# A change to a kernel

A Trainium2 kernel in Tile for eight cores. Each change is traced through the code before it is run; then its result is given, and at the end why.

## The inputs

From the reference program:

~~~python
kernel_name = 'mk_flamingo_gated_d1_seqx_r8_166864'
~~~

The reference program's inputs, by name, type and shape, before any split over the cores:

~~~text
x: bfloat16 [8, 128, 256]
ctx_2048: bfloat16 [8, 128, 256]
g_xattn: bfloat16 [1]
g_ffn: bfloat16 [1]
L0_ffn_wg_router: bfloat16 [32, 256]
L0_ffn_w_gate: bfloat16 [32, 256, 176]
L0_ffn_w_up: bfloat16 [32, 256, 176]
L0_ffn_w_down: bfloat16 [32, 176, 256]
L0_ffn_ws_gate: bfloat16 [256, 352]
L0_ffn_ws_up: bfloat16 [256, 352]
L0_ffn_ws_down: bfloat16 [352, 256]
~~~

## The kernel

This version passes the check below.

~~~python
from contextlib import ExitStack
import numpy as np
import ml_dtypes
from concourse import mybir
import concourse.bass as bass
ALL = ("core_a", "core_b", "hbm")
F32 = mybir.dt.float32
F32R = mybir.dt.float32r
BF = mybir.dt.bfloat16
ACT = mybir.ActivationFunctionType
OP = mybir.AluOpType
AX = mybir.AxisListType
GROUPS = [list(range(8))]
P = 128
NF = 6
F_TOT = 748
F_SIZE = [128] * 5 + [108]
BIG = 3.0e38
PART = ((0, 0, 64), (1, 0, 32), (1, 32, 16), (1, 48, 16))
PIECE = ((0, 0, 32), (0, 32, 32), (1, 0, 32), (2, 0, 16), (3, 0, 16))
def input_shard_spec():
    return {
        "x": (ALL, None, None),
        "ctx_2048": (ALL, None, None),
        "L0_ffn_w_gate": (ALL, None, None),
        "L0_ffn_w_up": (ALL, None, None),
        "L0_ffn_w_down": (ALL, None, None),
        "L0_ffn_ws_gate": (None, ALL),
        "L0_ffn_ws_up": (None, ALL),
        "L0_ffn_ws_down": (ALL, None),
    }
def _order():
    p = np.arange(P)
    i, j, v = p // 64, (p % 64) // 16, p % 16
    return 32 * j + 16 * i + v
def _const_early():
    c = np.zeros((P, 258), np.float32)
    p = np.arange(P)
    c[:, 0:128] = np.eye(P)
    c[:, 128:256] = (p[:, None] // 16) == (p[None, :] // 16)
    c[:, 256] = (p % 32) < 16
    c[:, 257] = (p % 32) >= 16
    return c.astype(ml_dtypes.bfloat16)
def _const_late():
    o = _order()
    c = np.zeros((P, 256), np.float32)
    c[:, 0:128] = -((o[:, None] >= o[None, :]).astype(np.float32))
    for f in range(4):
        c[32 * f, 128:256] = 1.0
    return c.astype(ml_dtypes.bfloat16)
def kernel(tc, ins, outs):
    nc = tc.nc
    out = outs[0]
    ce_dram = nc.inline_tensor(_const_early(), name="const_early")
    cl_dram = nc.inline_tensor(_const_late(), name="const_late")
    with (
        tc.tile_pool(name="sb", bufs=1) as sb,
        tc.tile_pool(name="wk", bufs=4) as wk,
        tc.tile_pool(name="ps", bufs=1, space=bass.MemoryType.PSUM) as ps,
        tc.tile_pool(name="dr", bufs=1, space=bass.MemoryType.DRAM) as dr,
        tc.manual_schedule(engines={mybir.EngineType.PE, mybir.EngineType.DVE, mybir.EngineType.Activation}),
        ExitStack() as stack,
    ):
        turn = [0]
        def bank(name, dtype=F32, at=None):
            if at is None:
                at = turn[0] % 8
            turn[0] = at + 1
            return ps.tile([P, 512] if dtype == F32 else [P, 1024], dtype, name=name, tag=f"b{at}", bufs=1)
        x_sb = sb.tile([P, 256], BF, name="x_sb")
        c_sb = sb.tile([P, 256], BF, name="c_sb")
        ce = sb.tile([P, 258], BF, name="ce")
        cl = sb.tile([P, 256], BF, name="cl")
        g_sb = sb.tile([P, 2], BF, name="g_sb")
        wr_sb = sb.tile([32, 256], BF, name="wr_sb")
        wg = sb.tile([P, 2, NF * P], BF, name="wg")
        wu = sb.tile([P, 2, NF * P], BF, name="wu")
        wd = sb.tile([P, NF, 256], BF, name="wd")
        nc.sync.dma_start(out=x_sb[:], in_=ins["x"][0])
        nc.sync.dma_start(out=c_sb[:], in_=ins["ctx_2048"][0])
        nc.sync.dma_start(out=ce[:], in_=ce_dram[:, :])
        nc.scalar.preload_act_table_set("abs_reciprocal_sqrt_and_small")
        for i, nm in enumerate(("g_xattn", "g_ffn")):
            nc.sync.dma_start(
                out=g_sb[:, i : i + 1],
                in_=ins[nm][:].unsqueeze(0).to_broadcast([P, 1]),
            )
        nc.sync.dma_start(out=wr_sb[:], in_=ins["L0_ffn_wg_router"][:, :])
        for wt, nm, ws in ((wg, "L0_ffn_w_gate", "L0_ffn_ws_gate"), (wu, "L0_ffn_w_up", "L0_ffn_ws_up")):
            src = ins[nm].rearrange("e (d p) f -> d p e f", p=P)
            for d in range(2):
                nc.sync.dma_start(
                    out=wt[:, d, 0:512].rearrange("p (e f) -> p e f", e=4), in_=src[d][:, :, 0:128]
                )
                for h in range(2):
                    nc.sync.dma_start(
                        out=wt[:, d, 512 + 128 * h : 608 + 128 * h].rearrange("p (e f) -> p e f", e=2),
                        in_=src[d][:, 2 * h : 2 * h + 2, 128:176],
                    )
            shared = ins[ws].rearrange("(d p) f -> p d f", p=P)
            nc.sync.dma_start(out=wt[:, :, 608:640], in_=shared[:, :, 0:32])
            nc.sync.dma_start(out=wt[:, :, 736:748], in_=shared[:, :, 32:44])
        nc.sync.dma_start(out=cl[:], in_=cl_dram[:, :])
        wdn = ins["L0_ffn_w_down"]
        nc.sync.dma_start(out=wd[:, 0:4, :], in_=wdn[:, 0:128, :].rearrange("e p d -> p e d"))
        for e in range(2):
            nc.sync.dma_start(
                out=wd[48 * e : 48 * e + 48, 4:6, :],
                in_=wdn[:, 128:176, :].rearrange("(h e) p d -> e p h d", h=2)[e],
            )
        nc.sync.dma_start(out=wd[96:128, 4, :], in_=ins["L0_ffn_ws_down"][0:32, :])
        nc.sync.dma_start(out=wd[96:108, 5, :], in_=ins["L0_ffn_ws_down"][32:44, :])
        ident = ce[:, 0:128]
        blk = ce[:, 128:256]
        par = [ce[:, 256:257], ce[:, 257:258]]
        uneg = cl[:, 0:128]
        sel = cl[:, 128:256]
        ones = sb.tile([P, 256], BF, name="ones")
        mones = sb.tile([P, P], BF, name="mones")
        floor = sb.tile([P, 1], F32, name="floor")
        eps = sb.tile([P, 1], F32, name="eps")
        mhalf = sb.tile([P, 1], F32, name="mhalf")
        onesd = sb.tile([P, P], F32R, name="onesd")
        onesr = sb.tile([P, P], F32R, name="onesr")
        onesf = sb.tile([P, P], F32, name="onesf")
        identf = sb.tile([P, P], F32R, name="identf")
        vT = sb.tile([P, 2, 8, 17], BF, name="vT")
        lt = sb.tile([P, 34], F32, name="lt")
        scan0 = sb.tile([P, 4, 8], BF, name="scan0")
        negm = [sb.tile([P, 2, 2, 32], BF, name=f"negm{u}") for u in range(4)]
        w5w = sb.tile([P, 8, 4, 32], BF, name="w5w")
        nc.vector.memset(ones[:], 1.0)
        nc.vector.memset(floor[:], 1e-26)
        nc.vector.memset(eps[:], 1e-5)
        nc.vector.memset(mones[:], -1.0)
        nc.gpsimd.memset(mhalf[:], -0.5)
        for u in range(4):
            nc.vector.memset(negm[u][:], 0.0)
        nc.gpsimd.memset(onesf[:], 1.0)
        nc.gpsimd.tensor_scalar(out=onesd[:], in0=onesf[:], scalar1=1.0 / 256.0, scalar2=None, op0=OP.mult)
        nc.gpsimd.tensor_copy(out=onesr[:], in_=onesf[:])
        nc.gpsimd.memset(vT[:, :, :, 16:17], 1.0)
        nc.gpsimd.memset(lt[:, 32:34], BIG)
        nc.gpsimd.memset(w5w[:], 0.0)
        nc.gpsimd.memset(scan0[:], 1.0)
        nc.gpsimd.memset(scan0[:, :, 0:1], 0.0)
        nc.gpsimd.tensor_copy(out=identf[:], in_=ident)
        xa = [sb.tile([P, 2, 8, n], BF, name=f"xa{i}") for i, n in enumerate((32, 32, 64))]
        wa = sb.tile([P, 8, 2, 4], BF, name="wa")
        yr = [sb.tile([P, 2, 8, PART[k][2]], BF, name=f"yr{k}") for k in range(4)]
        go = [sb.tile([m // 2, 16, 256], BF, name=f"go{k}") for k, (_, _, m) in enumerate(PIECE)]
        shared = xa + [wa] + yr + go
        cc = stack.enter_context(
            tc.collective(replica_groups=GROUPS, shared_outs=[t[:] for t in shared], sems=len(shared))
        )
        sem_of = {id(t): s for t, s in zip(shared, cc.sems)}
        def send(dst, src, **kw):
            n = cc.remote_dma_broadcast_einops(dst[:], src, remote_sem=sem_of[id(dst)], **kw)
            cc.wait_inc(sem_of[id(dst)], n, acquire=[dst[:]])
        st = sb.tile([P, 6], F32, name="st")
        mv = sb.tile([P, 2], F32, name="mv")
        ve = sb.tile([P, 1], F32, name="ve")
        r2 = sb.tile([P, 1], F32, name="r2")
        blkr = sb.tile([P, P], BF, name="blkr")
        cm = sb.tile([P, 2, 256], BF, name="cm")
        km = sb.tile([P, 2, 256], BF, name="km")
        ksq = sb.tile([P, 256], BF, name="ksq")
        qsq = sb.tile([P, 256], BF, name="qsq")
        rstd = sb.tile([P, 1], F32, name="rstd")
        rk = sb.tile([P, 256], BF, name="rk")
        rq = sb.tile([P, 256], BF, name="rq")
        q_sb = sb.tile([P, 256], BF, name="q_sb")
        qn = sb.tile([P, 256], BF, name="qn")
        th = sb.tile([P, 2], F32, name="th")
        xT = sb.tile([P, 2, 2, 64], BF, name="xT")
        kss = bank("kss", at=0)
        qss = bank("qss", at=1)
        tp = bank("tp", BF, at=3)
        def warm(n, t):
            for _ in range(n):
                nc.tensor.matmul(out=t[:, 576:1024].bitcast(F32), lhsT=ones[:, 0:128], rhs=ones[:, 0:224], start=True, stop=True)
        def warm_t(n, t, q=ident):
            for k in range(n):
                nc.tensor.transpose(out=t[:, 128 * (k % 2) : 128 + 128 * (k % 2)], in_=ones[:, 0:128], identity=q)
        def warm_f(n, t):
            for k in range(n):
                nc.tensor.matmul(out=t[:, 0:256], lhsT=ones[:, 0:128], rhs=ones[:], start=True, stop=True)
        warm(13, tp)
        nc.vector.bn_stats(out=st[:], in_=x_sb[:])
        nc.vector.bn_aggr(out=mv[:], in_=st[:])
        nc.scalar.activation(out=ksq[:], in_=c_sb[:], func=ACT.Square)
        nc.vector.tensor_scalar_add(out=ve[:], in0=mv[:, 1:2], scalar1=1e-5)
        nc.tensor.matmul(out=kss[:, 0:256], lhsT=blk, rhs=ksq[:], start=True, stop=True)
        nc.scalar.activation(out=qsq[:], in_=x_sb[:], func=ACT.Square, scale=-1.0, bias=mv[:, 0:1])
        nc.vector.reciprocal(out=r2[:], in_=ve[:])
        nc.vector.tensor_scalar_mul(out=blkr[:], in0=blk, scalar1=r2[:])
        nc.scalar.activation(out=rstd[:], in_=mv[:, 1:2], func=ACT.Abs_reciprocal_sqrt, bias=eps[:])
        for i in range(2):
            nc.vector.tensor_scalar_mul(out=cm[:, i, :], in0=c_sb[:], scalar1=par[i])
        nc.scalar.activation(out=rk[:], in_=kss[:, 0:256], func=ACT.Abs_reciprocal_sqrt, bias=floor[:])
        nc.tensor.matmul(out=qss[:, 0:256], lhsT=blkr[:], rhs=qsq[:], start=True, stop=True)
        nc.vector.tensor_scalar(
            out=q_sb[:], in0=x_sb[:], scalar1=mv[:, 0:1], scalar2=rstd[:], op0=OP.subtract, op1=OP.mult
        )
        for h in (slice(0, 128), slice(128, 256)):
            nc.scalar.activation(out=rq[:, h], in_=qss[:, h], func=ACT.Abs_reciprocal_sqrt, bias=floor[:])
        for d in range(2):
            nc.tensor.transpose(out=tp[:, 256 + d * 128 : 256 + (d + 1) * 128], in_=c_sb[:, d * 128 : (d + 1) * 128], identity=ident)
        wrT = sb.tile([P, 2, 33], F32R, name="wrT")
        for d in range(2):
            nc.tensor.transpose(out=tp[:, 512 + d * 32 : 544 + d * 32], in_=wr_sb[:, d * 128 : (d + 1) * 128], identity=ident[0:32, 0:32])
        for d in range(2):
            nc.tensor.transpose(out=tp[:, d * 128 : (d + 1) * 128], in_=x_sb[:, d * 128 : (d + 1) * 128], identity=ident)
        warm(3, tp)
        nc.vector.scalar_tensor_tensor(
            out=km[:, 0, :], in0=rk[:], scalar=1e12, in1=cm[:, 0, :], op0=OP.min, op1=OP.mult
        )
        for h in (slice(0, 128), slice(128, 256)):
            nc.vector.scalar_tensor_tensor(
                out=qn[:, h], in0=rq[:, h], scalar=1e12, in1=q_sb[:, h], op0=OP.min, op1=OP.mult
            )
        nc.vector.scalar_tensor_tensor(
            out=km[:, 1, :], in0=rk[:], scalar=1e12, in1=cm[:, 1, :], op0=OP.min, op1=OP.mult
        )
        nc.scalar.preload_act_table_set("natural_log_exp_and_others")
        for i in range(2):
            nc.vector.tensor_copy(
                out=xT[:, i].rearrange("p d (j v) -> p (d j) v", v=16),
                in_=tp[:, 0:256].rearrange("p (d j i v) -> p (d j) i v", d=2, j=4, i=2)[:, :, i, :],
            )
        nc.vector.tensor_scalar_mul(out=wrT[:, :, 0:32], in0=tp[:, 512:576].rearrange("p (d e) -> p d e", d=2), scalar1=0.5)
        def gate_mm(k, f, at=None, mid=None):
            fs = F_SIZE[f]
            if k == 2:
                pair = [bank("g_ps", at=at[0]), bank("u_ps", at=at[1])]
                outs_ = [p[0:fs, :] for p in pair]
            else:
                b_ps = bank("gu_ps", at=at)
                outs_ = [b_ps[0:fs, 0:256], b_ps[0:fs, 256:512]]
            for w_t, o in zip((wg, wu), outs_):
                for d in range(2):
                    nc.tensor.matmul(
                        out=o,
                        lhsT=w_t[:, d, f * 128 : f * 128 + fs],
                        rhs=xa[k][:, d].rearrange("p r t -> p (r t)"),
                        start=d == 0,
                        stop=d == 1,
                    )
                if mid and o is outs_[0]:
                    mid()
            return outs_
        UNIT = ((0, (0, 1)), (0, (2, 3)), (1, (2, 3)), (1, (0, 1)))
        def score_mm(i, js, banks):
            for qc in range(2):
                for j in js:
                    r = slice(32 * j, 32 * j + 32)
                    nc.tensor.matmul(
                        out=banks[j][:, qc * 256 : (qc + 1) * 256],
                        lhsT=qn[r, qc * 128 : (qc + 1) * 128],
                        rhs=km[r, i, :],
                        start=True,
                        stop=True,
                    )
        def max_direct(u, k, bk):
            nc.vector.tensor_reduce(
                out=negm[u][:, :, k, 0], in_=bk[:].rearrange("p (c k) -> p c k", c=2), axis=AX.X, op=OP.max
            )
        def max_copy(bk):
            sc = wk.tile([P, 512], BF, name="sc")
            nc.scalar.copy(out=sc[:], in_=bk[:])
            return sc
        def max_copied(u, k, qc, sc):
            junk = wk.tile([P, 256], BF, name="junk")
            nc.vector.tensor_scalar(
                out=junk[:], in0=sc[:, qc * 256 : (qc + 1) * 256], scalar1=1.0, scalar2=None,
                op0=OP.mult, op1=OP.max, accum_out=negm[u][:, qc, k, 0:1],
            )
        pbank = {}
        def prob_mm(u, k, at, w=0):
            i, js = UNIT[u]
            r = slice(32 * js[k], 32 * js[k] + 32)
            if (u, k) not in pbank:
                pbank[u, k] = bank("t_ps", at=at)
            warm_f(w, pbank[u, k])
            for kc in range(2):
                nc.tensor.matmul(
                    out=pbank[u, k][:, kc * 256 : (kc + 1) * 256],
                    lhsT=km[r, i, kc * 128 : (kc + 1) * 128],
                    rhs=qn[r, :],
                    start=kc == 0,
                    stop=False,
                )
        def max_t(u, mt_ps):
            for qc in range(2):
                nc.tensor.transpose(
                    out=mt_ps[0:64, qc * 128 : (qc + 1) * 128],
                    in_=negm[u][:, qc].rearrange("p j k -> p (j k)"),
                    identity=ident,
                )
            return mt_ps
        def max_evac(mt_ps):
            mt = wk.tile([64, 256], BF, name="mt")
            nc.vector.tensor_copy(out=mt[:], in_=mt_ps[0:64, 0:256])
            return mt
        def prob_max(u, mt):
            for kc in range(2):
                for k in range(2):
                    r = slice(32 * k, 32 * k + 32)
                    nc.tensor.matmul(
                        out=pbank[u, k][:, kc * 256 : (kc + 1) * 256],
                        lhsT=mones[r, 0:128],
                        rhs=mt[r, :],
                        start=False,
                        stop=kc == 1,
                    )
        def exps(u, ks=range(2)):
            pts = []
            for k in ks:
                pt = wk.tile([P, 2, 256], BF, name="pt", bufs=8)
                nc.scalar.activation(
                    out=pt[:], in_=pbank[u, k][:].rearrange("p (k q) -> p k q", k=2), func=ACT.Exp, scale=5.0
                )
                pts.append(pt)
            return pts
        def values(u, pts, ov):
            i, js = UNIT[u]
            for k, j in enumerate(js):
                for qc in range(2):
                    for kc in range(2):
                        nc.tensor.matmul(
                            out=ov[:, qc, j, :],
                            lhsT=pts[k][:, kc, qc * 128 : (qc + 1) * 128],
                            rhs=vT[:, kc, 2 * j + i, :],
                            start=kc == 0,
                            stop=kc == 1,
                        )
        def value_bank(at):
            o_ps = bank("o_ps", at=at)
            return o_ps[:, 0 : 2 * 4 * 17].rearrange("p (q h v) -> p q h v", q=2, h=4), o_ps
        x1 = sb.tile([P, 2, 2, 2, 64], F32R, name="x1")
        nc.gpsimd.tensor_copy(out=wrT[:, :, 32:33], in_=onesd[:, 0:2].unsqueeze(2))
        def residual(i, j0, nj, ov):
            js = slice(j0, j0 + nj)
            ts = slice(16 * j0, 16 * (j0 + nj))
            rec = wk.tile([P, 2, nj], F32, name=f"rec{nj}")
            nc.vector.reciprocal(out=rec[:], in_=ov[:, :, js, 16])
            yield
            at = wk.tile([P, 2, nj, 16], F32, name=f"at{nj}")
            nc.vector.tensor_tensor(
                out=at[:],
                in0=ov[:, :, js, 0:16],
                in1=rec[:].unsqueeze(3).to_broadcast([P, 2, nj, 16]),
                op=OP.mult,
            )
            yield
            nc.vector.scalar_tensor_tensor(
                out=x1[:, 0, :, i, ts],
                in0=at[:].rearrange("p d j v -> p d (j v)"),
                scalar=th[:, 0:1],
                in1=xT[:, i, :, ts],
                op0=OP.mult,
                op1=OP.add,
            )
            yield
            nc.vector.tensor_mul(out=x1[:, 1, :, i, ts], in0=x1[:, 0, :, i, ts], in1=x1[:, 0, :, i, ts])
        def norm_mm(i, ts, at, na=2):
            n = ts.stop - ts.start
            ms = bank("ms", at=at)
            for d in range(2):
                nc.tensor.matmul(
                    out=ms[:, 0 : na * n].rearrange("p (a t) -> p a t", a=na),
                    lhsT=onesd[:],
                    rhs=x1[:, 0:na, d, i, ts],
                    start=d == 0,
                    stop=d == 1,
                )
            return ms
        def centre(i, ts, ms):
            n = ts.stop - ts.start
            xc = wk.tile([P, 2, n], F32, name=f"xc{n}")
            nc.vector.tensor_tensor(
                out=xc[:],
                in0=x1[:, 0, :, i, ts],
                in1=ms[:, 0:n].unsqueeze(1).to_broadcast([P, 2, n]),
                op=OP.subtract,
            )
            return xc
        def variance(ms):
            m2 = wk.tile([P, 32], F32, name="m2")
            nc.scalar.activation(out=m2[:], in_=ms[:, 0:32], func=ACT.Square)
            var = wk.tile([P, 32], F32, name="var")
            nc.vector.scalar_tensor_tensor(
                out=var[:], in0=ms[:, 32:64], scalar=1e-5, in1=m2[:], op0=OP.add, op1=OP.subtract
            )
            return var
        def rsqrt(var):
            lv = wk.tile([P, 32], F32, name="lv")
            nc.scalar.activation(out=lv[:], in_=var[:], func=ACT.Ln)
            rs = wk.tile([P, 32], F32, name="rs")
            nc.scalar.activation(out=rs[:], in_=lv[:], func=ACT.Exp, scale=-0.5)
            return rs
        def normed(k, xc, rs, n):
            xnb = sb.tile([P, 2, n], BF, name=f"xnb{k}")
            nc.vector.tensor_tensor(
                out=xnb[:], in0=xc[:], in1=rs.unsqueeze(1).to_broadcast([P, 2, n]), op=OP.mult
            )
            send(xa[k], xnb[:], repeat="R p d t -> S p d R t")
        LO, HI = slice(0, 32), slice(32, 64)
        s0 = [bank("s_ps", at=4 + j) for j in range(4)]
        score_mm(0, range(4), s0)
        s1 = [bank("s_ps", at=j) for j in range(3)]
        warm_f(4, s1[0])
        score_mm(1, range(3), s1)
        max_direct(0, 0, s0[0])
        c02 = max_copy(s0[2])
        mtA = bank('mt_ps', BF, at=6)
        prob_mm(0, 0, 4)
        warm_t(1, mtA)
        c03 = max_copy(s0[3])
        nc.scalar.copy(
            out=vT[:, :, :, 0:16], in_=tp[:, 256:512].rearrange("p (d h v) -> p d h v", d=2, h=8)
        )
        nc.scalar.activation(out=th[:], in_=g_sb[:], func=ACT.Exp, scale=2.0)
        max_direct(0, 1, s0[1])
        max_t(0, mtA)
        prob_mm(1, 0, 7)
        prob_mm(0, 1, 5)
        s1.append(bank("s_ps", at=3))
        score_mm(1, [3], s1)
        c12 = max_copy(s1[2])
        c13 = max_copy(s1[3])
        max_copied(1, 0, 0, c02)
        max_copied(1, 0, 1, c02)
        mtA = max_evac(mtA)
        prob_max(0, mtA)
        prob_mm(1, 1, 2)
        nc.vector.tensor_scalar_add(out=th[:], in0=th[:], scalar1=1.0)
        max_copied(1, 1, 0, c03)
        max_copied(1, 1, 1, c03)
        mtB = bank('mt_ps', BF, at=6)
        max_t(1, mtB)
        ptA = exps(0)
        max_copied(2, 0, 0, c12)
        mtB = max_evac(mtB)
        max_copied(2, 0, 1, c12)
        nc.vector.reciprocal(out=th[:], in_=th[:])
        max_copied(2, 1, 0, c13)
        max_copied(2, 1, 1, c13)
        nc.vector.tensor_scalar(out=th[:], in0=th[:], scalar1=-2.0, scalar2=1.0, op0=OP.mult, op1=OP.add)
        prob_mm(2, 0, 3, 2)
        prob_max(1, mtB)
        ov0, _ = value_bank(5)
        values(0, ptA, ov0)
        pbank[2, 1] = bank("t_ps", at=4)
        warm_f(2, pbank[2, 1])
        prob_mm(2, 1, 4)
        mtC_ps = bank("mt_ps", BF, at=6)
        max_t(2, mtC_ps)
        ptB = exps(1)
        c10 = max_copy(s1[0])
        c11 = max_copy(s1[1])
        ovB, o_ps = value_bank(7)
        warm_f(1, o_ps)
        values(1, ptB, ovB)
        resA = residual(0, 0, 2, ov0)
        for _ in resA:
            pass
        msA = norm_mm(0, LO, 2)
        mtC = max_evac(mtC_ps)
        prob_max(2, mtC)
        prob_mm(3, 0, 0, 2)
        mtD = bank('mt_ps', BF, at=6)
        max_copied(3, 0, 0, c10)
        max_copied(3, 0, 1, c10)
        max_copied(3, 1, 0, c11)
        varA = variance(msA)
        max_copied(3, 1, 1, c11)
        max_t(3, mtD)
        prob_mm(3, 1, 1, 1)
        xcA = centre(0, LO, msA)
        resB = residual(0, 2, 2, ovB)
        next(resB)
        rsA = rsqrt(varA)
        normed(0, xcA, rsA[:], 32)
        mtD = max_evac(mtD)
        prob_max(3, mtD)
        next(resB)
        ptC = exps(2)
        for _ in resB:
            pass
        ptD = exps(3, [0])
        wrm = bank("wrm", at=3)
        for d in range(2):
            nc.tensor.matmul(out=wrm[:, 0:32], lhsT=onesd[:], rhs=wrT[:, d, 0:32], start=d == 0, stop=d == 1)
        ov1, _ = value_bank(5)
        values(2, ptC, ov1)
        gp = {}
        def mm(k, f, at=None, mid=None):
            gp[k, f] = gate_mm(k, f, at, mid)
        mm(0, 0, 6)
        msB = norm_mm(0, HI, 2)
        ptD += exps(3, [1])
        varB = variance(msB)
        xcB = centre(0, HI, msB)
        rsB = rsqrt(varB)
        mm(0, 1, 0, lambda: values(3, ptD, ov1))
        res = residual(1, 0, 4, ov1)
        next(res)
        nc.vector.tensor_tensor(
            out=wrT[:, :, 0:32], in0=wrT[:, :, 0:32], in1=wrm[:, 0:32].unsqueeze(1).to_broadcast([P, 2, 32]), op=OP.subtract
        )
        next(res)
        normed(1, xcB, rsB[:], 32)
        for _ in res:
            pass
        nc.scalar.preload_act_table_set("silu_and_others")
        tt = sb.tile([P, 2, NF, 512], BF, name="tt")
        wrep = sb.tile([P, 2, NF, 512], BF, name="wrep")
        hs = sb.tile([P, 2, NF, 512], BF, name="hs")
        for f in (4, 5):
            for c in range(2):
                nc.gpsimd.tensor_copy(
                    out=wrep[96 : F_SIZE[f], c, f, :], in_=th[96 : F_SIZE[f], 1:2].to_broadcast([F_SIZE[f] - 96, 512])
                )
        def gate_act(k, f, pair):
            fs = F_SIZE[f]
            n = 512 if k == 2 else 256
            sg = wk.tile([P, n], BF, name=f"sg{n}", bufs=6)
            nc.scalar.activation(out=sg[0:fs, :], in_=pair[0], func=ACT.Silu)
            pair.append(sg)
        def gate_mul(k, f, pair):
            fs = F_SIZE[f]
            sg = pair[2]
            if k == 2:
                nc.vector.tensor_mul(out=tt[0:fs, 1, f, :], in0=pair[1], in1=sg[0:fs, :])
            else:
                nc.vector.tensor_mul(
                    out=tt[0:fs, 0, f, :].rearrange("p (r t) -> p r t", r=8)[:, :, 32 * k : 32 * k + 32],
                    in0=pair[1].rearrange("p (r t) -> p r t", r=8),
                    in1=sg[0:fs, :].rearrange("p (r t) -> p r t", r=8),
                )
        def router_mm(at):
            lg_ps = bank("lg_ps", at=at)
            for d in range(2):
                nc.tensor.matmul(
                    out=lg_ps[:, 0:33], lhsT=x1[:, 0, d].rearrange("p i t -> p (i t)"), rhs=wrT[:, d, :],
                    start=d == 0, stop=False,
                )
            for d in range(2):
                nc.tensor.matmul(
                    out=lg_ps[:, 33:35], lhsT=x1[:, 1, d].rearrange("p i t -> p (i t)"), rhs=onesd[:, 0:2],
                    start=False, stop=d == 1,
                )
            return lg_ps
        rst = sb.tile([P, 1], F32, name="rst")
        mx8 = sb.tile([P, 8], F32, name="mx8")
        mr = sb.tile([P, 34], F32, name="mr")
        def router_stats(lg_ps):
            nv = sb.tile([P, 1], F32, name="nv")
            nc.vector.tensor_scalar(
                out=nv[:], in0=lg_ps[:, 32:33], scalar1=lg_ps[:, 32:33], scalar2=lg_ps[:, 33:34],
                op0=OP.mult, op1=OP.subtract,
            )
            nc.vector.tensor_copy(out=lt[:, 0:32], in_=lg_ps[:, 0:32])
            nc.vector.tensor_scalar(out=nv[:], in0=nv[:], scalar1=-1.0, scalar2=1e-5, op0=OP.mult, op1=OP.add)
            nc.gpsimd.tensor_tensor(out=rst[:], in0=nv[:], in1=mhalf[:], op=OP.pow)
            yield
            nc.vector.max(out=mx8[:], in_=lt[:])
            yield
            yield
            nc.vector.match_replace(out=mr[:], in_to_replace=mx8[:], in_values=lt[:], imm_value=-BIG)
        def spread_diag(lg_ps):
            dg = sb.tile([P, 2, 64], F32R, name="dg")
            nc.vector.tensor_scalar(out=dg[:, 0], in0=ident[:, 64:128], scalar1=rst[:], scalar2=None, op0=OP.mult)
            nc.vector.tensor_scalar(
                out=dg[:, 1], in0=ident[:, 64:128], scalar1=rst[:], scalar2=lg_ps[:, 32:33], op0=OP.mult, op1=OP.mult
            )
            return dg
        def spread_rs(at, dg):
            rs_ps = bank("rs_ps", at=at)
            nc.tensor.matmul(out=rs_ps[:, 0:128], lhsT=onesr[:], rhs=dg[:].rearrange("p a t -> p (a t)"), start=True, stop=True)
            return rs_ps
        def scaled(rs_ps):
            xs = sb.tile([P, 2, 64], F32, name="xs")
            nc.vector.tensor_tensor(
                out=xs[:], in0=x1[:, 0, :, 1], in1=rs_ps[:, 0:64].unsqueeze(1).to_broadcast([P, 2, 64]), op=OP.mult
            )
            return xs
        def shifted(k, xs, rs_ps):
            xnb = sb.tile([P, 2, 64], BF, name=f"xnb{k}")
            nc.vector.tensor_tensor(
                out=xnb[:], in0=xs[:], in1=rs_ps[:, 64:128].unsqueeze(1).to_broadcast([P, 2, 64]), op=OP.subtract
            )
            send(xa[k], xnb[:], repeat="R p d t -> S p d R t")
        def router_tanh():
            nmx = sb.tile([P, 1], F32, name="nmx")
            nc.vector.tensor_scalar(
                out=nmx[:], in0=rst[:], scalar1=mx8[:, 2:3], scalar2=-1.0, op0=OP.mult, op1=OP.mult
            )
            t = sb.tile([P, 32], F32, name="t")
            nc.scalar.activation(out=t[:], in_=lt[:, 0:32], func=ACT.Tanh, bias=nmx[:], scale=rst[:])
            wm = sb.tile([P, 8, 2, 4], BF, name="wm")
            nc.gpsimd.tensor_scalar(
                out=wm[:, :, 1, :], in0=mr[:, 0:32].rearrange("p (s e) -> p s e", s=8),
                scalar1=-2.0e38, scalar2=None, op0=OP.is_le,
            )
            return t, wm
        def router_weights(t, wm):
            den = sb.tile([P, 32], F32, name="den")
            nc.vector.tensor_scalar(out=den[:], in0=t[:], scalar1=-1.0, scalar2=1.0, op0=OP.mult, op1=OP.add)
            yield
            nc.vector.reciprocal(out=den[:], in_=den[:])
            yield
            ex = sb.tile([P, 32], F32, name="ex")
            zs = sb.tile([P, 1], F32, name="zs")
            nc.vector.scalar_tensor_tensor(
                out=ex[:], in0=t[:], scalar=1.0, in1=den[:], op0=OP.add, op1=OP.mult, accum_out=zs[:]
            )
            yield
            ew = sb.tile([P, 32], F32, name="ew")
            s6 = sb.tile([P, 1], F32, name="s6")
            nc.vector.scalar_tensor_tensor(
                out=ew[:], in0=mr[:, 0:32], scalar=-2.0e38, in1=ex[:], op0=OP.is_le, op1=OP.mult, accum_out=s6[:]
            )
            yield
            nc.vector.scalar_tensor_tensor(out=s6[:], in0=zs[:], scalar=1e-20, in1=s6[:], op0=OP.mult, op1=OP.add)
            nc.vector.reciprocal(out=s6[:], in_=s6[:])
            nc.gpsimd.tensor_scalar(
                out=wm[:, :, 0, :], in0=ew[:].rearrange("p (s e) -> p s e", s=8),
                scalar1=s6[:], scalar2=th[:, 1:2], op0=OP.mult, op1=OP.mult,
            )
            send(wa, wm[:], rearrange="R p S k e -> S p R k e")
        w5t = sb.tile([P, 2, 8, 64], BF, name="w5t")
        def capacity():
            mk = sb.tile([P, 4, 8], BF, name="mk")
            nc.vector.tensor_copy(out=mk[:], in_=wa[:, :, 1, :].rearrange("p r e -> p e r"))
            inc = sb.tile([P, 4, 8], BF, name="inc")
            nc.vector.tensor_tensor_scan(
                out=inc[:].rearrange("p e r -> p (e r)"), data0=scan0[:].rearrange("p e r -> p (e r)"),
                data1=mk[:].rearrange("p e r -> p (e r)"), initial=0.0, op0=OP.mult, op1=OP.add,
            )
            return mk, inc
        def capacity_mm(mk, inc):
            pos = bank("pos", at=3)
            nc.tensor.matmul(out=pos[:, 0:32], lhsT=uneg, rhs=mk[:].rearrange("p e r -> p (e r)"), start=True, stop=False)
            nc.tensor.matmul(out=pos[:, 0:32], lhsT=ones[:, 0:128], rhs=inc[:].rearrange("p e r -> p (e r)"), start=False, stop=True)
            nc.vector.scalar_tensor_tensor(
                out=w5w[:, :, :, 0],
                in0=pos[:, 0:32].rearrange("p (e r) -> p r e", e=4),
                scalar=384.0,
                in1=wa[:, :, 0, :],
                op0=OP.is_lt,
                op1=OP.mult,
            )
        def weights_t():
            w_ps = bank("w5t_ps", BF, at=7)
            for rr in range(8):
                nc.tensor.transpose(
                    out=w_ps[:, rr * 128 : (rr + 1) * 128],
                    in_=w5w[:, rr].rearrange("p j k -> p (j k)"),
                    identity=ident,
                )
            return w_ps[:].rearrange("k (r c t) -> k c r t", r=8, c=2)
        def weights_copy(wv, c):
            nc.scalar.copy(out=w5t[:, c], in_=wv[:, c])
        def spread(at):
            tiles = {}
            for f, b in enumerate(at):
                r = slice(32 * f, 32 * f + 32)
                tiles[f] = bank("w_ps", at=b)
                nc.tensor.matmul(
                    out=tiles[f][:], lhsT=sel[r, :], rhs=w5t[r, 0].rearrange("k r t -> k (r t)"), start=True, stop=True
                )
            return tiles
        def spread_copy(tiles, fs_):
            for f in fs_:
                fs = F_SIZE[f]
                nc.scalar.copy(out=wrep[0:fs, 0, f, :], in_=tiles[f][0:fs, :])
        def spread_dma(c, fs_):
            for f in fs_:
                e, n, m = (f, 1, 128) if f < 4 else (2 * (f - 4), 2, 48)
                nc.sync.dma_start(
                    out=wrep[0 : n * m, c, f, :],
                    in_=w5t[32 * e : 32 * (e + n) : 32, c].rearrange("k r t -> k (r t)").unsqueeze(1).to_broadcast([n, m, 512]),
                )
        def combine_direct(tiles, f):
            fs = F_SIZE[f]
            nc.vector.tensor_mul(out=hs[0:fs, 0, f, :], in0=tiles[f][0:fs, :], in1=tt[0:fs, 0, f, :])
        def combine(c, f, eng=nc.vector):
            fs = F_SIZE[f]
            eng.tensor_mul(out=hs[0:fs, c, f, :], in0=wrep[0:fs, c, f, :], in1=tt[0:fs, c, f, :])
        yb = [sb.tile([P, 2, 8, PART[k][2]], BF, name=f"yb{k}") for k in range(4)]
        def down(k, order=(2, 3, 0, 4, 1, 5)):
            c, t0, m = PART[k]
            first, last = slice(0, 4), slice(4, 8)
            every = slice(0, 8)
            for b, ds, rs in (
                ((0, (0,), every), (1, (1,), first), (2, (1,), last)),
                ((4, (0,), every), (5, (1,), every)),
                ((7, (0, 1), every),),
                ((3, (0, 1), every),),
            )[k]:
                n = (rs.stop - rs.start) * m
                whole = bank("y_ps", at=b)[:, 0 : len(ds) * n]
                for i, d in enumerate(ds):
                    for f in order:
                        fs = F_SIZE[f]
                        nc.tensor.matmul(
                            out=whole[:, i * n : (i + 1) * n].rearrange("p (r t) -> p r t", t=m),
                            lhsT=wd[0:fs, f, d * 128 : (d + 1) * 128],
                            rhs=hs[0:fs, c, f, :].rearrange("p (r t) -> p r t", r=8)[:, rs, t0 : t0 + m],
                            start=f == order[0],
                            stop=f == order[-1],
                        )
                nc.scalar.copy(
                    out=yb[k][:, ds[0] : ds[-1] + 1, rs], in_=whole.rearrange("p (d s t) -> p d s t", d=len(ds), t=m)
                )
            send(yr[k], yb[k][:], rearrange="R p d S t -> S p d R t")
        f_bank = {}
        def final_start(k):
            c, t0, m = PART[k]
            f_bank[k] = bank("f_ps", at=(2, 6, 0, 1)[k])[0:m, 0:256]
            for d in range(2):
                nc.tensor.matmul(
                    out=f_bank[k][:, d * 128 : (d + 1) * 128], lhsT=x1[:, 0, d, c, t0 : t0 + m], rhs=identf[:], start=d == 0, stop=False
                )
        def gathered(k):
            m = PART[k][2]
            ys = sb.tile([P, 2, m], F32R, name=f"ys{k}")
            if k == 0:
                src = yr[k]
                for n in (4, 2):
                    part = sb.tile([P, 2, n, m], BF, name=f"ys{k}_{n}")
                    nc.vector.tensor_tensor(out=part[:], in0=src[:, :, 0:n], in1=src[:, :, n : 2 * n], op=OP.add)
                    src = part
                nc.vector.tensor_tensor(out=ys[:], in0=src[:, :, 0], in1=src[:, :, 1], op=OP.add)
                return ys
            with nc.allow_low_precision("rounded for the single-pass transpose"):
                nc.vector.tensor_reduce(out=ys[:], in_=yr[k][:].rearrange("p d r t -> p d t r"), axis=AX.X, op=OP.add)
            return ys
        def final(k, ys):
            m = PART[k][2]
            fo = sb.tile([m, 256], BF, name=f"fo{k}")
            for d in range(2):
                f_ps = f_bank[k][:, d * 128 : (d + 1) * 128]
                nc.tensor.matmul(out=f_ps, lhsT=ys[:, d], rhs=identf[:], start=False, stop=d == 1)
            nc.scalar.copy(out=fo[:], in_=f_bank[k])
            for g, (part, t, n) in enumerate(PIECE):
                if part == k:
                    send(go[g], fo[t : t + n, :], repeat="R (j v) d -> S (R j) v d", sizes={"v": 16})
        def store(eng, g):
            part, t, n = PIECE[g]
            c, t0, m = PART[part]
            o = out.rearrange("b (j i v) d -> i b j (v d)", j=4, i=2)[c]
            eng.dma_start(
                out=o[:, (t0 + t) // 16 : (t0 + t + n) // 16, :], in_=go[g][:].rearrange("p v d -> p (v d)")
            )
        def act(k, f):
            gate_act(k, f, gp[k, f])
        def mul(k, f):
            gate_mul(k, f, gp[k, f])
        mm(0, 2, 1)
        act(0, 0)
        act(0, 1)
        mm(0, 3, 2)
        lg = router_mm(3)
        stats = router_stats(lg)
        next(stats)
        mul(0, 0)
        act(0, 2)
        mm(0, 4, 4)
        next(stats)
        act(0, 3)
        mul(0, 1)
        next(stats)
        act(0, 4)
        mm(0, 5, 5)
        dg = spread_diag(lg)
        act(0, 5)
        mm(1, 0, 6)
        mm(1, 1, 0)
        rs1 = spread_rs(7, dg)
        for _ in stats:
            pass
        t, wm = router_tanh()
        mul(0, 2)
        act(1, 0)
        xs = scaled(rs1)
        weights = router_weights(t, wm)
        next(weights)
        shifted(2, xs, rs1)
        next(weights)
        mul(0, 3)
        act(1, 1)
        mm(1, 2, 3)
        next(weights)
        mul(0, 4)
        act(1, 2)
        for _ in weights:
            pass
        mul(0, 5)
        mul(1, 0)
        mm(1, 3, 1)
        act(1, 3)
        mul(1, 1)
        mm(1, 4, 7)
        act(1, 4)
        mul(1, 2)
        mm(1, 5, 2)
        act(1, 5)
        mm(2, 0, (4, 5))
        ranks = capacity()
        mul(1, 3)
        act(2, 0)
        mm(2, 1, (6, 0))
        mul(1, 4)
        act(2, 1)
        capacity_mm(*ranks)
        mul(2, 0)
        mul(1, 5)
        wv = []
        mm(2, 2, (1, 3), lambda: wv.append(weights_t()))
        weights_copy(wv[0], 0)
        spread_dma(0, (4, 5))
        mul(2, 1)
        act(2, 2)
        weights_copy(wv[0], 1)
        spread_dma(1, range(NF))
        mul(2, 2)
        mm(2, 3, (4, 5))
        a = spread([2, 6, 0, 1])
        act(2, 3)
        combine_direct(a, 2)
        spread_copy(a, [0])
        combine(0, 0, nc.gpsimd)
        mul(2, 3)
        mm(2, 4, (7, 3))
        spread_copy(a, [1])
        combine_direct(a, 3)
        mm(2, 5, (2, 6))
        act(2, 4)
        combine(0, 1)
        mul(2, 4)
        act(2, 5)
        combine(0, 4, nc.gpsimd)
        combine(0, 5)
        mul(2, 5)
        combine(1, 0, nc.gpsimd)
        combine(1, 1, nc.gpsimd)
        combine(1, 2)
        combine(1, 3)
        combine(1, 4)
        combine(1, 5)
        down(0, (2, 0, 3, 1, 4, 5))
        down(1)
        ys0 = gathered(0)
        down(2)
        down(3)
        final_start(0)
        ys1 = gathered(1)
        final(0, ys0)
        for k in range(1, 4):
            final_start(k)
        ys2 = gathered(2)
        final(1, ys1)
        ys3 = gathered(3)
        final(2, ys2)
        final(3, ys3)
        for g, eng in enumerate((nc.sync, nc.scalar, nc.sync, nc.gpsimd, nc.scalar)):
            store(eng, g)
~~~

## The check

Each version is built for the chip and then run in the instruction-level simulator with its race detector on. The run must end, and the outputs must be finite and agree with the reference within bounds. A version can fail by a data race, a semaphore race, a deadlock, NaN or inf, wrong values, a read of memory that it has not written, or a refusal by the build. The simulator fills memory that was never written with NaN and refuses most reads of bytes that still belong to an earlier tile. Tile gives a tile its slot at its first write; tiles of one tag take their slots in the order in which the code first writes them, while other ready work may be reordered; a deadlock over slots is found when the kernel is built.

## Change 1, to the kernel above

~~~diff
--- before.py
+++ after.py
@@ -119,7 +119,6 @@
         mones = sb.tile([P, P], BF, name="mones")
         floor = sb.tile([P, 1], F32, name="floor")
         eps = sb.tile([P, 1], F32, name="eps")
-        mhalf = sb.tile([P, 1], F32, name="mhalf")
         onesd = sb.tile([P, P], F32R, name="onesd")
         onesr = sb.tile([P, P], F32R, name="onesr")
         onesf = sb.tile([P, P], F32, name="onesf")
@@ -133,7 +132,6 @@
         nc.vector.memset(floor[:], 1e-26)
         nc.vector.memset(eps[:], 1e-5)
         nc.vector.memset(mones[:], -1.0)
-        nc.gpsimd.memset(mhalf[:], -0.5)
         for u in range(4):
             nc.vector.memset(negm[u][:], 0.0)
         nc.gpsimd.memset(onesf[:], 1.0)
@@ -206,7 +204,7 @@
             nc.scalar.activation(out=rq[:, h], in_=qss[:, h], func=ACT.Abs_reciprocal_sqrt, bias=floor[:])
         for d in range(2):
             nc.tensor.transpose(out=tp[:, 256 + d * 128 : 256 + (d + 1) * 128], in_=c_sb[:, d * 128 : (d + 1) * 128], identity=ident)
-        wrT = sb.tile([P, 2, 33], F32R, name="wrT")
+        wrT = sb.tile([P, 2, 34], F32R, name="wrT")
         for d in range(2):
             nc.tensor.transpose(out=tp[:, 512 + d * 32 : 544 + d * 32], in_=wr_sb[:, d * 128 : (d + 1) * 128], identity=ident[0:32, 0:32])
         for d in range(2):
@@ -339,6 +337,9 @@
             return o_ps[:, 0 : 2 * 4 * 17].rearrange("p (q h v) -> p q h v", q=2, h=4), o_ps
         x1 = sb.tile([P, 2, 2, 2, 64], F32R, name="x1")
         nc.gpsimd.tensor_copy(out=wrT[:, :, 32:33], in_=onesd[:, 0:2].unsqueeze(2))
+        nc.gpsimd.tensor_scalar(
+            out=wrT[:, :, 33:34], in0=onesd[:, 0:2].unsqueeze(2), scalar1=-1.0, scalar2=None, op0=OP.mult
+        )
         def residual(i, j0, nj, ov):
             js = slice(j0, j0 + nj)
             ts = slice(16 * j0, 16 * (j0 + nj))
@@ -543,12 +544,12 @@
             lg_ps = bank("lg_ps", at=at)
             for d in range(2):
                 nc.tensor.matmul(
-                    out=lg_ps[:, 0:33], lhsT=x1[:, 0, d].rearrange("p i t -> p (i t)"), rhs=wrT[:, d, :],
+                    out=lg_ps[:, 0:34], lhsT=x1[:, 0, d].rearrange("p i t -> p (i t)"), rhs=wrT[:, d, :],
                     start=d == 0, stop=False,
                 )
             for d in range(2):
                 nc.tensor.matmul(
-                    out=lg_ps[:, 33:35], lhsT=x1[:, 1, d].rearrange("p i t -> p (i t)"), rhs=onesd[:, 0:2],
+                    out=lg_ps[:, 34:36], lhsT=x1[:, 1, d].rearrange("p i t -> p (i t)"), rhs=onesd[:, 0:2],
                     start=False, stop=d == 1,
                 )
             return lg_ps
@@ -558,12 +559,11 @@
         def router_stats(lg_ps):
             nv = sb.tile([P, 1], F32, name="nv")
             nc.vector.tensor_scalar(
-                out=nv[:], in0=lg_ps[:, 32:33], scalar1=lg_ps[:, 32:33], scalar2=lg_ps[:, 33:34],
-                op0=OP.mult, op1=OP.subtract,
+                out=nv[:], in0=lg_ps[:, 32:33], scalar1=lg_ps[:, 33:34], scalar2=lg_ps[:, 34:35],
+                op0=OP.mult, op1=OP.add,
             )
             nc.vector.tensor_copy(out=lt[:, 0:32], in_=lg_ps[:, 0:32])
-            nc.vector.tensor_scalar(out=nv[:], in0=nv[:], scalar1=-1.0, scalar2=1e-5, op0=OP.mult, op1=OP.add)
-            nc.gpsimd.tensor_tensor(out=rst[:], in0=nv[:], in1=mhalf[:], op=OP.pow)
+            nc.gpsimd.tensor_scalar(out=rst[:], in0=nv[:], scalar1=1e-5, scalar2=-0.5, op0=OP.add, op1=OP.pow)
             yield
             nc.vector.max(out=mx8[:], in_=lt[:])
             yield
~~~

### Trace

1. The hunks in order.
 - `mhalf` tile removed (SBUF, [P,1] F32).
 - Its gpsimd memset removed.
 - `wrT` widens from [P,2,33] to [P,2,34] F32R.
 - A new gpsimd `tensor_scalar` writes `wrT[:, :, 33:34]` from `onesd`.
 - `router_mm`: the first pair of matmuls writes bank 3 columns 0:34 instead of 0:33; the second pair writes 34:36 instead of 33:35.
 - `router_stats`: the first op reads columns 32, 33, 34 with mult and add; the second vector op on `nv` goes away; the gpsimd `tensor_tensor` pow with `mhalf` becomes a gpsimd `tensor_scalar` with add 1e-5, then pow -0.5.

2. Is `mhalf` still named anywhere? In the old text it occurs in the tile line, the memset and `in1=mhalf[:]` of `router_stats`. All three are in the diff, so no dangling name is left. The memset was not a marker for anything else: its neighbours on the Pool queue, the `onesf` memset and later ops, do not read it.

3. Space. `wrT` grows by 2 × 4 = 8 bytes per partition and `mhalf` gives back 4 before padding. The growth is negligible.

4. The widened `wrT`: who writes each column before the readers?
 - Columns 0:32 are written by `nc.vector.tensor_scalar_mul(out=wrT[:, :, 0:32], ...)`, later by the subtraction of `wrm`.
 - Column 32 is written by the gpsimd `tensor_copy` from `onesd[:, 0:2].unsqueeze(2)`.
 - Column 33 is written by the new instruction directly after it.
 The matmul readers are `rhs=wrT[:, d, 0:32]` for `wrm`, which stops at 32, and `rhs=wrT[:, d, :]` in `router_mm`, now 34 columns. All 34 are written, for d=0 and d=1 alike, because the new output spans both d.

5. Legality of the new instruction.
 - Output `wrT[:, :, 33:34]` has shape [128,2,1]; input `onesd[:, 0:2].unsqueeze(2)` has shape [128,2,1]. They match.
 - Both are in SBUF, so GpSimd may touch them.
 - Offsets: column 33 starts at byte 132 of the row, and d=1 at 4·(34+33) = 268. Both are multiples of 4.
 - dtype: the output is F32R. The matmul needs rounded F32R producers, and the tile is written as F32R just as `onesd` is by `nc.gpsimd.tensor_scalar(out=onesd[:], ...)`, the same instruction with the same op, an immediate and `scalar2=None`.
 - Value: -1/256, a power of two, exact under any rounding.

6. Ordering of that write. It reads `onesd`, written earlier on Pool. Could one Q7 core read another's unwritten share? The Trainium skill's GPSIMD page says consecutive Pool instructions are no barrier between the cores, but core k serves the same partitions 16k to 16k+15 in both, and both operands start at partition 0. Between Pool and the PE reader, Tile tracks the read of `wrT[:, d, :]` after the write and puts the semaphore in. Pool is not in the `manual_schedule` set, yet dependencies come from accesses, so being reorderable does not remove the edge. The DVE subtraction touches 0:32 only and is disjoint in bytes.

7. The matmul group in bank 3. `lg_ps = bank("lg_ps", at=3)` is [128,512] F32. Run by hand:
 - x1[:,0,0] × wrT[:,0,:], start=True: clears the bank's bits, writes columns 0..33, sets their bits.
 - d=1, start=False: the bits of 0..33 are set, so it accumulates.
 - x1[:,1,0] × onesd[:,0:2], start=False, into 34:36: those bits were cleared by the first matmul and no one set them, so it overwrites.
 - d=1, stop=True: bits of 34, 35 are set, so it accumulates.
 Would an overlap spoil a column? 0:34 and 34:36 are disjoint. With only the first out line moved, the bits would have had 33:35 add the mean square onto column 33; the second out line moved as well, which closes it. Shapes: rhs N=34 against out 34; N=2 against out 2. Width 34 is even, no stricter than the old 33.

8. The meaning of the columns. Column 32 = Σ x1/256 = mean m. Column 33 = -m, from exact negations of the same products. Column 34 = Σ x1²/256 = q. `onesd` holds 1/256 in every column, so 34 and 35 are equal, and 35 is never read.

9. First op of `router_stats`: `in0=lg_ps[:, 32:33], scalar1=lg_ps[:, 33:34], scalar2=lg_ps[:, 34:35]`, mult then add: m·(-m) + q = q - m², the variance. Before, it formed m² - q and then times -1 plus 1e-5. The new sign is already right, so no negation is missing. On legality: one tensor input comes from PSUM, and the Trainium skill's PSUM page says pointer scalars do not count toward the one-input limit. Both pointer scalars are F32, and all three start on partition 0.

10. The pow. `in0=nv[:], scalar1=1e-5, scalar2=-0.5, op0=OP.add, op1=OP.pow`: (var + 1e-5)^-0.5. If scalar order were swapped, the base would be -0.5; but `router_tanh` and `q_sb` use scalar1 with op0 and scalar2 with op1, so the order is right. Could the base be negative and give NaN? The previous code fed the same quantity to pow with rounding of the same size; the eps term stays. Does GpSimd accept pow as op1 of a `tensor_scalar`? The printed kernel shows pow on this engine in `tensor_tensor`, and two-op `tensor_scalar` on it with immediates (`onesd`) and pointers (`wm`). Both ops are arithmetic, operands are SBUF F32. The Trainium skill does not say which ALU ops are allowed in that form; some uncertainty remains, but no printed line forbids it.

11. Dependencies around `rst`. `nv` is written once by DVE and read by Pool: a tracked RAW edge. The removed DVE op held no semaphore for others; its output was read only by the pow. Between the `nv` write and the next DVE op there is now just the `lt` copy, which reads `lg_ps[:, 0:32]` and does not depend on `nv`. `rst` is read by DVE in `spread_diag` and `router_tanh`, and by ACT as `scale=rst[:]`; those edges stay.

12. Other readers of `lg_ps`: `spread_diag` takes `lg_ps[:, 32:33]`, still +m. `lt[:, 0:32]` takes logits 0:32, untouched. `lt[:, 32:34]` keeps BIG from its memset, so the indices `mx8[:, 2:3]` hold. Bank 3 is next taken by `mm(1, 2, 3)`, written in the code after `spread_diag(lg)`, so neither slot order nor a deadlock cycle changes. Remote sends are not altered.

13. Weighing. Nothing found reads unwritten bytes, mixes columns or loses an edge. The riskiest new access is column 33 of `wrT`, closed by the new gpsimd write at `33:34` over both d, with 34:36 moved clear of it. The residual risk is a build refusal of add followed by pow on GpSimd. The forecast is that the version passes.

Verdict before the run: it passes the check (chance of passing: 88 in 100).

### Result

The version was refused by the build.

~~~text
AssertionError: tensor_scalar on nc.gpsimd: op0=add and op1=pow must each be one of bypass, add, subtract, mult, max, min, is_equal, is_gt, is_ge, is_le, is_lt, the Pool engine's TENSOR_SCALAR op set (neuron-cc: NCC_IXCG966 "Instruction engine check failed (Pool)"; a bit-vector op pair is a Vector-engine-only form there, NCC_IBIR766). not_equal and the bit-vector ops run on nc.vector.tensor_scalar; divide, pow, mod and abs_max on neither engine's tensor_scalar
~~~

## Trying a fix

The message refuses a `tensor_scalar` on `nc.gpsimd` with op0=add and op1=pow. Only the rewritten `rst` line in `router_stats` has that pair: `scalar1=1e-5, scalar2=-0.5, op0=OP.add, op1=OP.pow`. The Pool list for this form holds add but not pow, and the message bars pow from the Vector engine's `tensor_scalar` as well. The version that passes raised `nv` to `mhalf` by `tensor_tensor`, another form, so step 10's precedent did not carry over. A repair must supply the power through that form, which needs the -0.5 tile and its memset again, and must still add 1e-5 first. A Pool `tensor_scalar` with add alone does so and keeps the Vector instruction removed. The other printed Pool `tensor_scalar` calls use mult or is_le, both listed; the negated-mean column stays.

~~~diff
--- before.py
+++ after.py
@@ -120,4 +120,5 @@
         floor = sb.tile([P, 1], F32, name="floor")
         eps = sb.tile([P, 1], F32, name="eps")
+        mhalf = sb.tile([P, 1], F32, name="mhalf")
         onesd = sb.tile([P, P], F32R, name="onesd")
         onesr = sb.tile([P, P], F32R, name="onesr")
@@ -133,4 +134,5 @@
         nc.vector.memset(eps[:], 1e-5)
         nc.vector.memset(mones[:], -1.0)
+        nc.gpsimd.memset(mhalf[:], -0.5)
         for u in range(4):
             nc.vector.memset(negm[u][:], 0.0)
@@ -564,5 +566,6 @@
             )
             nc.vector.tensor_copy(out=lt[:, 0:32], in_=lg_ps[:, 0:32])
-            nc.gpsimd.tensor_scalar(out=rst[:], in0=nv[:], scalar1=1e-5, scalar2=-0.5, op0=OP.add, op1=OP.pow)
+            nc.gpsimd.tensor_scalar(out=nv[:], in0=nv[:], scalar1=1e-5, scalar2=None, op0=OP.add)
+            nc.gpsimd.tensor_tensor(out=rst[:], in0=nv[:], in1=mhalf[:], op=OP.pow)
             yield
             nc.vector.max(out=mx8[:], in_=lt[:])
~~~

Add alone is in the printed list, and the `tensor_tensor` pow is the form of the passing version, so the refusal should go. `nv` becomes q - m² + 1e-5 before the power. The in-place Pool add covers the same partitions as the pow, and Tile tracks both edges on `nv`. Space grows by one small tile that fitted before. The remaining risk is a fault in the new column 33 or the matmul columns that the refusal hid; it looks small. Chance of passing: 93 in 100.

The patched version passed the check.

The run confirms that the refusal is gone and that column 33 and the matmul columns pass as changed; the patched version was not run on a chip. The patch cures the fault for the check: no `tensor_scalar` with `pow` is left. It gives up the removal of `mhalf` and the single Pool instruction, since Pool now runs two. The Vector instruction stays removed. The eps add could also go to `nc.vector`. The text before the run says that a repair "must supply the power through that form", which is too strict: the kernel's own `rsqrt` forms the same power with `ACT.Ln` and `ACT.Exp`, so the `tensor_tensor` form was one choice among others.

## Why change 1 failed

What decides the case is the op set of the instruction form on the engine, and the rule comes from the build's message. Before the change the power was safe in `nc.gpsimd.tensor_tensor(out=rst[:], in0=nv[:], in1=mhalf[:], op=OP.pow)`, with the exponent held in a tile, while the eps was added by a separate instruction.

On a chip. The build refuses this version, so no program exists and nothing reaches a chip.

The trace in hindsight. Step 10 went wrong. It asked the right question, "Does GpSimd accept pow as op1 of a `tensor_scalar`?", then answered from two separate facts: `pow` appears in a `tensor_tensor` on that engine, and two-op `tensor_scalar` appears there with other ops. The second fact was also misread: `onesd` has `scalar2=None`, so it is a one-op form, and the only two-op `tensor_scalar` on that engine in the kernel before the change is the `mult`, `mult` line of `wm` in `router_weights`. That the two combine was assumed. The aside on swapped scalars is wrong as well: the base would be the variance minus 0.5, not -0.5. "no printed line forbids it" closed the step on the absence of a rule.

The printed code held a hint. The earlier kernel filled a whole tile with a constant -0.5 and spent a separate Vector op on the sign and the eps, where, with the sign already right, one two-op `tensor_scalar` would have served if `pow` were allowed in it. Every `tensor_scalar` on `nc.gpsimd` in it uses only `mult` or `is_le`. That pattern suggests a limit without proving it.

Step 13 did name "a build refusal of add followed by pow on GpSimd" as the residual risk, but the 88 gave it little weight. Steps 7 and 9 hold: columns 0:34 and 34:36 are disjoint, and the sign of the variance is right. The patched version keeps both and passes.

To carry over. When an ALU op moves from `tensor_tensor` to `tensor_scalar`, check that op against the new instruction's own op set on that engine: here `pow` passes in the first on `nc.gpsimd` and is refused in the second. A constant tile that an immediate could replace is a reason to ask which form is legal.
